# A change to a kernel

A Trainium2 kernel in raw Bass. Each change is traced through the code before it is run; then its result is given, and at the end why.

## The inputs

From the reference program:

~~~python
kernel_name = 'mk_conv_seq_d2_conv_nchw192_r2_2932e1'
~~~

The reference program's inputs, by name, type and shape:

~~~text
x: float32 [8, 96, 64, 64]
L0_conv_router_w: float32 [4, 96]
L0_conv_router_b: float32 [4]
L0_conv_fc1_w: float32 [4, 192, 96]
L0_conv_fc1_b: float32 [4, 192]
L0_conv_fc2_w: float32 [4, 96, 192]
L0_conv_fc2_b: float32 [4, 96]
L0_conv_scale: float32 [1]
L1_conv_gamma: float32 [96]
L1_conv_beta: float32 [96]
L1_conv_W_in: float32 [96, 384]
L1_conv_conv_w: float32 [192, 4]
L1_conv_conv_b: float32 [192]
L1_conv_W_xproj: float32 [192, 38]
L1_conv_W_dt: float32 [6, 192]
L1_conv_b_dt: float32 [192]
L1_conv_A_log: float32 [192, 16]
L1_conv_D: float32 [192]
L1_conv_W_out: float32 [192, 96]
~~~

## The kernel

This version passes the check below. Parts that the changes do not touch are left out, as marked.

~~~python
import concourse.bass as bass
from concourse import mybir
from contextlib import ExitStack
import numpy as np
IMGS, C, PIX = 8, 96, 4096
E, HID = 4, 192
DI, NST, RANK, TAPS = 192, 16, 6, 4
P = 128
CH = 512
NCH = PIX // CH
NT = DI * NST // P
HT = E * HID // P
# ... lines 13 to 17 left out
BODIES = 2 * NCH
LN_EPS = 1e-5
BATCH = 4
NB = NT // BATCH
# ... lines 22 to 26 left out
RING = 3
# ... lines 28 to 37 left out
def selectors():
# ... lines 39 to 47 left out
    gate = np.zeros((3 * E, HT, P), np.float32)
    for m in range(HT):
        for p in range(P):
            gate[(m * P + p) // HID::E, m, p] = 1
    return {
        "c_perm": perm.reshape(P, -1), "c_mask": mask, "c_red": red, "c_gate": gate.reshape(3 * E, -1),
# ... lines 54 to 69 stand in the diff
    def __init__(self, uses, base):
        self.at, seen = {}, [0] * WB
# ... lines 72 to 86 stand in the diff
def piece_uses(j):
# ... lines 88 to 123 stand in the diff
    f32, bf16 = mybir.dt.float32, mybir.dt.bfloat16
    ALU, ACT, AX = mybir.AluOpType, mybir.ActivationFunctionType, mybir.AxisListType
    ctx = ExitStack()
    with ctx:
        def sb(name, shape, dt=f32):
            return ctx.enter_context(nc.sbuf_tensor(name, shape, dt))
        def sem(name):
            return ctx.enter_context(nc.semaphore(name))
        def dram(name, shape):
            return nc.dram_tensor(name, shape, f32, kind="Internal").ap()
# ... lines 134 to 140 left out
        w2 = sb("w2", [P, HT, C])
# ... lines 142 to 163 left out
        wo0 = sb("wo0", [P, C])
        wo1 = sb("wo1", [P, C])
        red = sb("red", [P, GRP])
        gsel = sb("gsel", [3 * E, HT, P], bf16)
# ... lines 168 to 173 stand in the diff
        gT = sb("gT", [3 * E, CH], bf16)
        xp = sb("xp", [C, CH])
        hid = sb("hid", [P, HT, CH])
        x2p = sb("x2p", [C, CH])
        xc = sb("xc", [C, CH])
        sq = sb("sq", [C, CH])
# ... lines 180 to 187 left out
        cR = sb("cR", [P, 2, QUADS, CH])
        X = sb("X", [P, SLOTS, BATCH, CH])
        carry = sb("carry", [P, NT])
# ... lines 191 to 197 stand in the diff
        ps = [ctx.enter_context(nc.psum_tensor(f"ps{i}", [P, CH], f32)) for i in range(8)]
        p_a, p_b, p_y, p_w = ps[0:RING], ps[3], ps[4], ps[5:8]
        s_ld = sem("weights_loaded")
# ... lines 201 to 210 left out
        s_pr = [sem(f"work_bank{i}_ready") for i in range(WB)]
        s_pf = [sem(f"work_bank{i}_free") for i in range(WB)]
# ... lines 213 to 230 left out
        s_sum = sem("y_summed")
        s_ev = sem("y_evacuated")
# ... lines 233 to 235 left out
        s_win = [sem("window0_loaded"), sem("window1_loaded")]
        s_met = sem("waits_met")
        s_xp = sem("piece_loaded")
        s_sqr = sem("ln_square")
        s_rs = sem("ln_rstd")
        s_xn = sem("ln_done")
        s_x2s = sem("x2_stored")
# ... lines 243 to 248 stand in the diff
        def piece_number(img, q, rev):
# ... lines 250 to 255 stand in the diff
        def _(sp):
            def wait_alone(semaphore, value):
                sp.wait_ge(semaphore, value)
                sp.sem_inc(s_met, 1)
# ... lines 260 to 288 left out
            def store_x2(image, j, pc, u):
                bank, at = u.at["Y2"]
                wait_alone(s_pf[bank], at + 2)
                sp.dma_start(x2_d[bass.ds(image, 1), :, bass.ds(j * CH, CH)].rearrange("o c t -> (o c) t"), x2p[:, :]).then_inc(s_x2s, 16)
# ... lines 293 to 323 left out
            def load_high(b, par):
                wait_alone(s_shi, b * 32 + 64)
                for k in range(4):
                    sp.dma_start(hi[GRP * k:GRP * k + GRP, par, :, :], hi_d[par, :, :].rearrange("(x c) t -> c x t", c=GRP)).then_inc(s_hi, 16)
# ... lines 328 to 330 left out
            def pad(i):
                for start in (0, PADW - (TAPS - 1)):
                    sp.dma_start(xn_d[bass.ds(i, 1), :, start:start + TAPS - 1].rearrange("o c t -> (o c) t"), zero).then_inc(s_pad, 16)
                for k in range(PIX // 1024):
                    sp.dma_start(xn_d[bass.ds(i, 1), C:C + 1, TAPS - 1 + 1024 * k:TAPS - 1 + 1024 * (k + 1)].rearrange("o c t -> (o c) t"),
                                 one).then_inc(s_pad, 16)
            load_piece(0, 0)
            with sp.Fori(0, NCH - 1) as j:
                pad(j)
# ... lines 340 to 353 stand in the diff
            load_bc(0, 0)
            load_high(0, 0)
            def store_out(img, chunk, u):
                bank, at = u.at["OUT"]
                wait_alone(s_pf[bank], at + 2)
                sp.dma_start(A["out"][bass.ds(img, 1), :, bass.ds(chunk * CH, CH)].rearrange("o c t -> (o c) t"), xf[:, :]).then_inc(s_out, 16)
            def load_residual(img, chunk, f):
                wait_alone(s_x2s, (img + 1) * (NCH * 16) + 16)
                wait_alone(s_out, f * 16 + 16)
                sp.dma_start(xf[:, :], x2_d[bass.ds(img, 1), :, bass.ds(chunk * CH, CH)].rearrange("o c t -> (o c) t")).then_inc(s_xf, 16)
            def store_y(low, n, chunk):
                wait_alone(s_ev, n * 2 + (3 if low else 4))
                sp.dma_start(y_d[bass.ds(chunk, 1), low, :, :].rearrange("o p t -> (o p) t"), yf[:, low, :]).then_inc(s_ys[low], 16)
            def load_y(low, stored, chunk, after):
                wait_alone(s_ys[low], stored * 16 + 16)
                wait_alone(s_sum, after)
                sp.dma_start(yb[:, low, :], y_d[bass.ds(chunk, 1), low, :, :].rearrange("o p t -> (o p) t")).then_inc(s_yl[low], 16)
            def body(img, q, rev, odd, head, last, before, p0, u, even, ahead):
                fin = before == 1
                n, pc = body_number(img, q, rev, odd), piece_number(img, q, rev)
                par, nxt, j = odd, 1 - odd, q + (NCH // 2) * rev
                nimg = next_image(img)
                nrev = (rev == 1) != (last and odd == 1)
                bank, at = u.at["D1"]
                wait_alone(s_pr[bank], at + 1)
                if last and rev:
                    load_window(nimg, odd, par, (img + 1) * NCH + NCH // 2)
                elif last:
                    load_window(img, NCH - 1 - odd, par, None)
# ... lines 383 to 392 stand in the diff
                load_low(n + 1, nxt)
# ... lines 394 to 402 stand in the diff
                    store_y(1, n, chunk_of(q, rev, odd))
                if nrev:
# ... lines 405 to 421 stand in the diff
                sp.wait_ge(s_ys[k], 16 * NCH * IMGS + 16)
                sp.wait_ge(s_win[k], 16 * (IMGS * BODIES // 2 + 1))
                sp.wait_ge(s_yl[k], 16 * NCH * IMGS)
            for replicated in (s_lo, s_hi, s_b, s_c):
                sp.wait_ge(replicated, 64 * (IMGS * BODIES + 1))
        @block.tensor
        def _(pe):
            mm = nc.tensor.matmul
            pe.wait_ge(s_ld, 16 * N_LOADS)
            mm(ps[0][0:1, 0:DI + 2 * P], bet[:, :], w_in[:, :], start=True, stop=True).then_inc(s_setup_pe, 1)
            mm(ps[1][:, 0:DI], wxT[:, 0:P], wdt[:, :], start=True, stop=True).then_inc(s_setup_pe, 1)
            mm(ps[2][0:DR, 0:DI], wxT[:, P:DI], wdt[:, :], start=True, stop=True).then_inc(s_setup_pe, 1)
            for q in range(QUADS):
                last = mm(ps[3][:, NT * q:NT * q + NT], X[:, 0, 0, P * q:P * q + P], araw[:, :], start=True, stop=True)
# ... lines 436 to 438 left out
            with pe.Fori(0, IMGS) as i:
                for half in range(2):
                    pe.wait_ge(s_xl[half], i * 64 + 64)
                    pe.wait_ge(s_rc, i * 2 + half + 1)
                    for b in range(16):
                        last = mm(ps[6 + half][:, E * b:E * b + E], bR[0:C, half, b // 4, P * (b % 4):P * (b % 4) + P],
                                  wr[:, :], start=True, stop=True)
                    last.then_inc(s_rt, 1)
            def begin(u, name):
                bank, at = u.at[name]
                pe.wait_ge(s_pf[bank], at + 1)
                return p_w[bank]
            def ready(u, name, last):
                last.then_inc(s_pr[u.at[name][0]], 1)
            def gates_transposed(image, j, u):
                out = begin(u, "GT")
                for s in range(4):
                    last = mm(out[0:3 * E, P * s:P * s + P],
                              g3[:, bass.ds(image * (PIX // P) + (j * 4 + s), 1), :].rearrange("p o e -> p (o e)"),
                              identb[:, :], start=True, stop=True)
                ready(u, "GT", last)
            def hidden(m, pc, u):
                if m == 0:
                    pe.wait_ge(s_xp, pc * 16 + 16)
                ready(u, f"H{m}", mm(begin(u, f"H{m}")[:, :], w1[:, P * m:P * m + P], xp[:, :], start=True, stop=True))
            def gate_rows(m, u, gt):
                if m == 0:
                    bank, at = gt.at["GT"]
                    pe.wait_ge(s_pf[bank], at + 2)
# ... lines 468 to 483 stand in the diff
            def project(half, par, rev, u):
                out, a, m = begin(u, f"U{half}"), P * half, (P, DR)[half]
                for t in range(TAPS):
                    at = 2 * (TAPS - 1) - t if rev else t
                    last = mm(out[0:m, :], w_u[:, t, a:a + m], win[:, par, at:at + CH], start=(t == 0), stop=(t == TAPS - 1))
                ready(u, f"U{half}", last)
            def project_z(half, par, u):
# ... lines 491 to 497 stand in the diff
                    ready(u, name, mm(out[0:m, :], w_d[1][:, a:a + m], xr[1][:, par, :], start=False, stop=True))
            def y_begin(low, n, f, par):
                pe.wait_ge(s_ev, n * 2 + (2 if low else 3))
                mm(p_y[:, :], diag[low][:, :], xr[low][0:(P, DR)[low], par, :], start=True, stop=False, skip_group_check=True)
                if f is not None:
                    pe.wait_ge(s_yl[low], f * 16 + 16)
                    mm(p_y[:, :], ident[:, :], yb[:, low, :], start=False, stop=False, skip_group_check=True)
            def sum_states(n, s, par):
                pe.wait_ge(s_hc, n * NB + (s + 2))
                for j in range(BATCH):
# ... lines 508 to 543 stand in the diff
                par, nxt, j = odd, 1 - odd, q + (NCH // 2) * rev
                nrev = (rev == 1) != (last and odd == 1)
                urev = (rev == 1) != last
                nimg = next_image(img)
# ... lines 548 to 607 stand in the diff
            for credit in (*s_pf, s_bh):
                act.sem_inc(credit, 1)
            act.sem_inc(s_ev, 2)
            act.wait_ge(s_setup_pe, 3)
            A_(w_g[C:C + 1, :], ps[0][0:1, 0:DI + 2 * P], ACT.Copy).then_inc(s_setup_act, 1)
            A_(w_d[0][:, 0:DI], ps[1][:, 0:DI], ACT.Copy).then_inc(s_setup_act, 1)
            A_(w_d[1][0:DR, 0:DI], ps[2][0:DR, 0:DI], ACT.Copy).then_inc(s_setup_act, 1)
            act.wait_ge(s_gm, 1)
            A_(amat[:, :], amat[:, :], ACT.Exp).then_inc(s_setup_act, 1)
# ... lines 617 to 620 left out
            def begin(u, name):
                bank, at = u.at[name]
                act.wait_ge(s_pr[bank], at + 1)
                return p_w[bank]
            def free(u, name, ins):
                ins.then_inc(s_pf[u.at[name][0]], 1)
            def main_tables():
                nc.scalar.preload_act_table_set("natural_log_exp_and_others")
            def copy_gates(u):
                free(u, "GT", A_(gT[:, :], begin(u, "GT")[0:3 * E, :], ACT.Copy))
            def gelu(u, tiles):
# ... lines 632 to 641 stand in the diff
                bank, at = u.at["VAR"]
                act.wait_ge(s_pf[bank], at + 2)
                A_(sq[:, :], sq[:, :], ACT.Exp, scale=-0.5).then_inc(s_rs, 1)
# ... lines 645 to 663 left out
            def copy_dt(k, u, b):
                act.wait_ge(s_dtx[k], b + 1)
                free(u, f"D{k}", A_(LOG[k], p_w[u.at[f"D{k}"][0]][0:ROWS_OF[k], :], ACT.Copy))
            def copy_b(n, h, par):
                if h == 0:
                    act.wait_ge(s_b, n * 64 + 64)
                act.wait_ge(s_bh, n * HIGH + (h + 1))
                A_(p_b[:, :], bR[:, par, h, :], ACT.Copy).then_inc(s_pb, 1)
            def exp_dA(n, i, par):
# ... lines 673 to 677 left out
                _, group = tile(i)
                dt = lo[:, group - HIGH, :] if i < LOW * BATCH else hi[:, par, group, :]
                A_(p_a[i % RING][:, :], dt, ACT.Exp, scale=amat[:, column(i):column(i) + 1]).then_inc(s_exp, 1)
            def evacuate(n, low, f):
                act.wait_ge(s_ys[low], f * 16 + 16)
                act.wait_ge(s_sum, n * NB + (4 + (LOW if low else NB)))
                A_(yf[:, low, :], p_y[:, :], ACT.Copy).then_inc(s_ev, 1)
            with act.Fori(0, NCH - 1) as j:
# ... lines 686 to 697 stand in the diff
            for k in (1, 0):
                softplus_start(k, rest, 0)
                if k == 1:
                    copy_bc(rest, 0)
# ... lines 702 to 706 left out
            def body(img, q, rev, odd, head, last, before, p0, u, even, ahead):
                n, pc = body_number(img, q, rev, odd), piece_number(img, q, rev)
                par, nxt = odd, 1 - odd
                nrev = (rev == 1) != (last and odd == 1)
                for i in range(NT):
# ... lines 712 to 718 left out
                        copy_bc(u, n + 1)
                        softplus_log(1, n + 1)
                    if i == 2:
# ... lines 722 to 748 stand in the diff
                        silu_x(u, par)
# ... lines 750 to 758 stand in the diff
            dve.sem_inc(s_scan, 8)
            dve.sem_inc(s_rc, 2)
            step = [0]
            def link(ins):
                step[0] += 1
                ins.then_inc(s_cst, 1)
# ... lines 765 to 770 stand in the diff
            link(V.tensor_scalar(w2[:, :, :], w2[:, :, :], scl[:, :], None, ALU.mult))
            link(V.tensor_scalar(b2f[:, :], b2f[:, :], scl[0:3 * E, :], None, ALU.mult))
            link(V.tensor_copy(b2s[:, 0, :], b2f[:, :]))
            link(V.tensor_tensor(b2r[:, :], b2f[:, :], b2s[:, 0, :], ALU.subtract))
            link(V.tensor_copy(b2s[:, 1, :], b2r[:, :]))
# ... lines 776 to 836 left out
            def begin(u, name):
                bank, at = u.at[name]
                dve.wait_ge(s_pr[bank], at + 1)
                return p_w[bank]
            def free(u, name, ins):
                ins.then_inc(s_pf[u.at[name][0]], 1)
            def gate_hidden(m, u):
# ... lines 844 to 858 stand in the diff
            def make_dt(k, u, b, par):
                v = p_w[u.at[f"D{k}"][0]][0:ROWS_OF[k], :]
                dve.wait_ge(s_sp[k], b * 3 + 3)
                V.scalar_tensor_tensor(v, v, 0.0, LOG[k], op0=ALU.max, op1=ALU.add).then_inc(s_dt[k], 1)
                dve.wait_ge(s_dt[k], b + 1)
                V.tensor_tensor(DTX[k], v, xr[k][0:ROWS_OF[k], par, :], ALU.mult).then_inc(s_dtx[k], 1)
# ... lines 865 to 872 left out
            def scan(n, i, rev, par, head):
                s, j = divmod(i, BATCH)
                if j == 0:
# ... lines 876 to 879 left out
                    if not head:
                        dve.wait_ge(s_carry, n * NB + (s + 2 - NB))
                dve.wait_ge(s_exp, n * NT + (i + 1))
                a, h = p_a[i % RING][:, :], X[:, slot(par, s), j, :]
                if rev:
                    a, h = a[:, ::-1], h[:, ::-1]
# ... lines 886 to 907 stand in the diff
                fin = before == 1
                n, pc = body_number(img, q, rev, odd), piece_number(img, q, rev)
                par, nxt = odd, 1 - odd
# ... lines 911 to 940 stand in the diff
            pool.sem_inc(s_hc, 1)
            pool.sem_inc(s_xn, 1)
            pool.sem_inc(s_carry, 1)
            def normalise(pc):
                pool.wait_ge(s_rs, pc + 1)
                pool.wait_ge(s_xns, pc * 16 + 16)
                G.tensor_tensor(xnp[:, :], xc[:, :], sq[:, :], ALU.mult).then_inc(s_xn, 1)
# ... lines 948 to 952 left out
                x = X[:, slot(par, s), :, :]
                return x.rearrange("p (b a) t -> p b a t", a=2) if s < LOW else x
            def times_b(n, s, par):
# ... lines 956 to 963 stand in the diff
                if s == 0:
                    pool.wait_ge(s_c, n * 64 + 64)
                pool.wait_ge(s_scan, n * NT + (BATCH * (s + 1) + 8))
                pool.sem_inc(s_seen, 1)
                G.tensor_copy(carry[:, BATCH * s:BATCH * s + BATCH], X[:, slot(par, s), :, 0 if rev else CH - 1]).then_inc(s_carry, 1)
                pool.wait_ge(s_carry, n * NB + (s + 2))
                G.tensor_tensor(batch(par, s), batch(par, s), quads(cR, par, s), ALU.mult).then_inc(s_hc, 1)
# ... lines 971 to 974 left out
            def body(img, q, rev, odd, head, last, before, p0, u, even, ahead):
                n, pc = body_number(img, q, rev, odd), piece_number(img, q, rev)
                par, nxt = odd, 1 - odd
                for s in range(4):
                    times_c(n, s, par, rev)
                    if s == 1 and not odd:
                        normalise(pc - 1)
                times_b(n + 1, 0, nxt)
# ... lines 983 to 991 stand in the diff
    return np.concatenate([rows[:end - DR], low, low])
def kernel(**inputs):
# ... lines 994 to 1022 left out
    arrays, A = {}, {}
# ... lines 1024 to 1026 left out
        A[name] = nc.dram_tensor(f"in_{name}", v.shape, mybir.dt.from_np(v.dtype), kind="ExternalInput").ap()
# ... lines 1028 to 1031 left out
~~~

## The check

Each version is built for the chip and then run in the instruction-level simulator with its race detector on. The run must end, and the outputs must be finite and agree with the reference within bounds. A version can fail by a data race, a semaphore race, a deadlock, NaN or inf, wrong values, a read of memory that it has not written, or a refusal by the build. The simulator fills memory that was never written with NaN and refuses most reads of bytes that still belong to an earlier tile.

## Change 1, to the kernel above

~~~diff
--- before.py
+++ after.py
@@ -54,16 +54,18 @@
         "c_ident": np.eye(P, dtype=np.float32), "c_mean": np.full((C, C), 1.0 / C, np.float32),
     }
 WB = 3
-D_BANKS = ([("D1", 1), ("D0", 2)], [("D1", 0), ("D0", 1)])
+D_BANKS = [("D1", 2), ("D0", 1)]
+Y_BANK = 0
 def bank_uses(odd, next_rev, fin):
     if odd:
-        out = [("OUT", 0)] if fin else []
+        out = [("OUT", 1)] if fin else []
         z = [("Z0", 1), ("Z1", 2)] if next_rev else []
-        return (D_BANKS[1] + [("H3", 2)] + out + [("H4", 1), ("H5", 0), ("G3", 2), ("G4", 1), ("Y2", 0), ("G5", 2), ("U0", 1), ("U1", 2)] + z)
-    out = [("OUT", 1)] if fin else []
-    z = [("Z0", 1), ("Z1", 2)] if next_rev else []
-    return (D_BANKS[0] + [("GT", 0), ("MU", 0), ("VAR", 0)] + out
-            + [("H0", 2), ("H1", 0), ("H2", 1), ("G0", 2), ("G1", 0), ("G2", 1), ("U0", 2), ("U1", 0)] + z)
+        return (D_BANKS + [("Y2", Y_BANK), ("H3", 2), ("H4", 1), ("H5", 2), ("G3", 1), ("G4", 2)] + out
+                + [("G5", 2), ("U0", 1), ("U1", 2)] + z)
+    out = [("OUT", 2)] if fin else []
+    z = [("Z0", 2), ("Z1", 1)] if next_rev else []
+    return (D_BANKS + [("MU", 0), ("VAR", 0), ("GT", 0), ("H0", 2), ("H1", 1), ("H2", 0)] + out
+            + [("G0", 1), ("G1", 0), ("G2", 2), ("U0", 1), ("U1", 0)] + z)
 def count(uses, bank):
     return sum(b == bank for _, b in uses)
 class Uses:
@@ -72,15 +74,18 @@
         for name, bank in uses:
             self.at[name] = (bank, base[bank] + seen[bank])
             seen[bank] += 1
-PRO_MOE = ([("GT", 2)] + [(f"H{m}", m % 3) for m in range(HT)] + [(f"G{m}", 1 - m % 2) for m in range(HT)] + [("Y2", 2)])
-PRO_PIECE = PRO_MOE + [("MU", 2), ("VAR", 2)]
-PRO_U = [("U0", 0), ("U1", 1)]
-PRO_D = [("D1", 1), ("D0", 0)]
-PRO = [count(PRO_PIECE, i) * (NCH - 1) + count(PRO_MOE, i) + 2 * count(PRO_U, i) + count(PRO_D, i) for i in range(WB)]
+        if "Y2" not in self.at:
+            self.at["Y2"] = (Y_BANK, base[Y_BANK] - 1)
+PRO_PIECE = ([("GT", 2)] + [(f"H{m}", m % 3) for m in range(HT)] + [(f"G{m}", 1 - m % 2) for m in range(HT)]
+             + [("Y2", 2), ("MU", 2), ("VAR", 2)])
+PRO_U = [("U0", 1), ("U1", 2)]
+PRO_D = [("D1", 2), ("D0", 1)]
+PRO_LAST = [("GT", 2)] + [(f"H{m}", m % 3) for m in range(HT)] + [(f"G{m}", 1 + m % 2) for m in range(HT)] + [("Y2", Y_BANK)]
+PRO = [count(PRO_PIECE, i) * (NCH - 1) + count(PRO_LAST, i) + 2 * count(PRO_U, i) + count(PRO_D, i) for i in range(WB)]
 def prologue_uses():
-    at = [count(PRO_PIECE, i) * (NCH - 1) + count(PRO_MOE, i) for i in range(WB)]
+    at = [count(PRO_PIECE, i) * (NCH - 1) for i in range(WB)]
     out = []
-    for uses in (PRO_U, PRO_U, PRO_D, D_BANKS[0]):
+    for uses in (PRO_LAST, PRO_U, PRO_U, PRO_D, D_BANKS):
         out.append(Uses(uses, at))
         at = [at[i] + count(uses, i) for i in range(WB)]
     return out
@@ -88,36 +93,44 @@
     return Uses(PRO_PIECE, [j * count(PRO_PIECE, i) for i in range(WB)])
 def kinds():
     half = NCH // 2
-    return [(0, 0, 1, False, None), (0, 1, half - 2, False, 0), (0, half - 1, 1, True, 0),
+    return [(0, 0, 1, False, 1), (0, 1, half - 2, False, 0), (0, half - 1, 1, True, 0),
             (1, 0, 1, False, 0), (1, 1, half - 2, False, 1), (1, half - 1, 1, True, 1)]
 def pair_uses(run):
     rev, _, _, last, before = run
     return (bank_uses(False, rev == 1, before == 1), bank_uses(True, (rev == 1) != last, rev == 1))
-TAIL = [("OUT", 0)]
-PER_IMAGE = [sum(n * (count(a, i) + count(b, i)) for run in kinds() for n in [run[2]] for a, b in [pair_uses(run)])
-             + count(TAIL, i) for i in range(WB)]
-def bodies(eng, body, tail):
-    with eng.Fori(0, IMGS) as img:
-        start = [PRO[i] + img * PER_IMAGE[i] for i in range(WB)]
-        for run in kinds():
-            rev, p0, pairs, last, before = run
-            even, odd = pair_uses(run)
-            per = [count(even, i) + count(odd, i) for i in range(WB)]
-            def pair(q):
-                base = [start[i] + (q - p0) * per[i] for i in range(WB)]
-                first = Uses(even, base)
-                base = [base[i] + count(even, i) for i in range(WB)]
-                second = Uses(odd, base)
-                base = [base[i] + count(odd, i) for i in range(WB)]
-                body(img, q, rev, 0, p0 == 0, last, before, p0, first, first, second)
-                body(img, q, rev, 1, False, last, rev, p0, second, first, Uses(D_BANKS[0], base))
-            if pairs > 1:
-                with eng.Fori(p0, p0 + pairs) as q:
-                    pair(q)
-            else:
-                pair(p0)
-            start = [start[i] + pairs * per[i] for i in range(WB)]
-        tail(img, Uses(TAIL, start))
+def fills(run, i):
+    even, odd = pair_uses(run)
+    return run[2] * (count(even, i) + count(odd, i))
+PER_IMAGE = [sum(fills(run, i) for run in kinds()) for i in range(WB)]
+def bodies(eng, body):
+    def go(img, run, start):
+        rev, p0, pairs, last, before = run
+        even, odd = pair_uses(run)
+        per = [count(even, i) + count(odd, i) for i in range(WB)]
+        def pair(q):
+            base = [start[i] + (q - p0) * per[i] for i in range(WB)]
+            first = Uses(even, base)
+            base = [base[i] + count(even, i) for i in range(WB)]
+            second = Uses(odd, base)
+            base = [base[i] + count(odd, i) for i in range(WB)]
+            body(img, q, rev, 0, p0 == 0, last, before, p0, first, first, second)
+            body(img, q, rev, 1, False, last, rev, p0, second, first, Uses(D_BANKS, base))
+        if pairs > 1:
+            with eng.Fori(p0, p0 + pairs) as q:
+                pair(q)
+        else:
+            pair(p0)
+        return [start[i] + fills(run, i) for i in range(WB)]
+    opening, rest = kinds()[0], kinds()[1:]
+    start = go(0, (*opening[:4], None), PRO)
+    with eng.Fori(0, IMGS - 1) as img:
+        at = [start[i] + img * PER_IMAGE[i] for i in range(WB)]
+        for run in rest:
+            at = go(img, run, at)
+        go(img + 1, opening, at)
+    at = [start[i] + (IMGS - 1) * PER_IMAGE[i] for i in range(WB)]
+    for run in rest:
+        at = go(IMGS - 1, run, at)
 def chunk_of(q, rev, odd):
     return (NCH - 1 - odd) - q * 2 if rev else q * 2 + odd
 def moe_mamba(nc, A):
@@ -168,6 +181,7 @@
         ident = sb("ident", [P, P])
         identb = sb("identb", [P, P], bf16)
         mean = sb("mean", [C, C])
+        centre = sb("centre", [C, C])
         konst = sb("konst", [P, 1])
         EPS = konst[:, 0:1]
         g3 = sb("g3", [P, BLK, 3 * E], bf16)
@@ -191,7 +205,7 @@
         yf = sb("yf", [P, 2, CH])
         yb = sb("yb", [P, 2, CH])
         yr0 = sb("yr0", [P, CH])
-        yr1 = sb("yr1", [P, CH])
+        yr1 = sb("yr1", [P, 2, CH])
         sz0 = sb("sz0", [P, 2, CH])
         sz1 = sb("sz1", [P, 2, CH])
         xf = sb("xf", [C, CH])
@@ -243,6 +257,7 @@
         s_xns = sem("xn_stored")
         s_xf = sem("residual_loaded")
         s_out = sem("out_stored")
+        s_tail = sem("last_chunk")
         block = ctx.enter_context(nc.Block())
         def body_number(img, q, rev, odd):
             return img * BODIES + q * 2 + (NCH * rev + odd)
@@ -250,6 +265,10 @@
             return NCH + img * NCH + q + (NCH // 2) * rev
         def piece_before(img, j):
             return (img, NCH - 1) if isinstance(j, int) and j == 0 else (next_image(img), j - 1)
+        def finished(img, q, rev, odd):
+            if rev:
+                return img, chunk_of(q, rev, odd) + 1, img * NCH + q * 2 + odd - 1
+            return img - 1, 0, img * NCH - 1
         def next_image(img):
             return (img + 1) % IMGS
         @block.sync
@@ -340,14 +359,14 @@
                 store_x2(0, j, j, piece_uses(j))
                 load_piece(0, j + 1)
                 store_xn(0, j, j)
-            last = NCH - 1
-            pad(last)
-            store_x2(0, last, last, piece_uses(last))
+            pad(NCH - 1)
+            last_piece, _, _, rest, _ = prologue_uses()
+            bank, at = last_piece.at["G5"]
+            sp.wait_ge(s_pr[bank], at + 1)
             load_piece(1, 0)
             sp.wait_ge(s_pad, 16 * (2 + PIX // 1024) * IMGS)
             for c in range(2):
                 load_window(0, c, c, NCH - 1)
-            rest = prologue_uses()[2]
             store_low(0, rest)
             store_high(0, rest)
             load_low(0, 0)
@@ -383,10 +402,10 @@
                 else:
                     load_window(img, chunk_of(q, rev, odd) + (-2 if rev else 2), par, None if rev else (img + 1) * NCH - (p0 == 0))
                 if fin:
-                    load_residual(img, chunk_of(q, rev, odd) + 1, img * NCH + q * 2 + odd - 1)
+                    load_residual(*finished(img, q, rev, odd))
+                if not odd:
+                    store_x2(*piece_before(img, j), pc - 1, u)
                 store_low(nxt, u)
-                if before == 0:
-                    store_y(0, n - 1, NCH - 1 if rev else q * 2 + odd - 1)
                 if rev:
                     load_y(0, (img + 1) * NCH, chunk_of(q, rev, odd), n * NB + 2)
                 wait_alone(s_exp, n * NT + LOW * BATCH)
@@ -394,9 +413,11 @@
                 wait_alone(s_hc, n * NB + 1)
                 load_bc(n + 1, nxt)
                 store_high(nxt, u)
+                if before == 0:
+                    store_y(0, n - 1, NCH - 1 if rev else q * 2 + odd - 1)
+                load_high(n + 1, nxt)
                 if fin:
-                    store_out(img, chunk_of(q, rev, odd) + 1, u)
-                load_high(n + 1, nxt)
+                    store_out(*finished(img, q, rev, odd)[:2], u)
                 if not odd:
                     store_xn(*piece_before(img, j), pc - 1)
                 if not rev:
@@ -405,17 +426,18 @@
                     following = NCH - 1 if not rev else chunk_of(q, rev, odd) - 1
                     load_y(1, (img + 1) * NCH, following, n * NB + 5)
                 if odd:
-                    store_x2(nimg, j, pc, u)
+                    bank, at = u.at["H5"]
+                    wait_alone(s_pr[bank], at + 1)
                     if last and rev:
                         load_piece((img + 2) % IMGS, 0)
                     else:
                         load_piece(nimg, j + 1)
-            def tail(img, u):
-                load_residual(img, 0, img * NCH + (NCH - 1))
-                store_out(img, 0, u)
-            bodies(sp, body, tail)
+            bodies(sp, body)
+            load_residual(IMGS - 1, 0, IMGS * NCH - 1)
+            sp.wait_ge(s_tail, 2)
+            sp.dma_start(A["out"][IMGS - 1, :, 0:CH], xf[:, :]).then_inc(s_out, 16)
             sp.wait_ge(s_out, 16 * IMGS * NCH + 16)
-            sp.wait_ge(s_x2s, 16 * NCH * (IMGS + 1) + 16)
+            sp.wait_ge(s_x2s, 16 * NCH * (IMGS + 1))
             sp.wait_ge(s_xns, 16 * NCH * (IMGS + 1))
             sp.wait_ge(s_xp, 16 * NCH * (IMGS + 1) + 16)
             for k in range(2):
@@ -468,16 +490,17 @@
                 ready(u, f"G{m}", mm(begin(u, f"G{m}")[:, :], gsel[:, m, :], gT[:, :], start=True, stop=True))
             def expert_out(m, u, gu):
                 if m == 0:
-                    begin(u, "Y2")
-                bank, at = gu.at[f"G{m}"]
-                pe.wait_ge(s_pf[bank], at + 2)
-                mm(p_w[u.at["Y2"][0]][0:C, :], w2[:, m, :], hid[:, m, :], start=(m == 0), stop=False)
+                    mm(begin(u, "Y2")[0:C, :], ident[0:C, 0:C], xp[:, :], start=True, stop=False)
+                if gu is not None:
+                    bank, at = gu.at[f"G{m}"]
+                    pe.wait_ge(s_pf[bank], at + 2)
+                mm(p_w[u.at["Y2"][0]][0:C, :], w2[:, m, :], hid[:, m, :], start=False, stop=False)
             def expert_bias(u):
                 for s in range(3):
                     last = mm(p_w[u.at["Y2"][0]][0:C, :], b2s[:, s, :], gT[:, :], start=False, stop=(s == 2))
                 ready(u, "Y2", last)
             def ln_mean(u):
-                ready(u, "MU", mm(begin(u, "MU")[0:C, :], mean[:, :], x2p[:, :], start=True, stop=True))
+                ready(u, "MU", mm(begin(u, "MU")[0:C, :], centre[:, :], x2p[:, :], start=True, stop=True))
             def ln_var(pc, u):
                 pe.wait_ge(s_sqr, pc + 1)
                 ready(u, "VAR", mm(begin(u, "VAR")[0:C, :], mean[:, :], sq[:, :], start=True, stop=True))
@@ -491,7 +514,9 @@
                 a = DI + P * half
                 ready(u, f"Z{half}", mm(begin(u, f"Z{half}")[:, :], w_g[:, a:a + P], win[:, par, TAPS - 1:TAPS - 1 + CH],
                                         start=True, stop=True))
-            def project_dt(par, u):
+            def project_dt(par, x, u):
+                bank, at = x.at["U1"]
+                pe.wait_ge(s_pf[bank], at + 2)
                 outs = begin(u, "D1"), begin(u, "D0")
                 for out, name, a, m in ((outs[0], "D1", P, DR + BC), (outs[1], "D0", 0, P)):
                     mm(out[0:m, :], w_d[0][:, a:a + m], xr[0][:, par, :], start=True, stop=False)
@@ -508,36 +533,44 @@
                     last = mm(p_y[GRP * j:GRP * j + GRP, :], red[:, :], X[:, slot(par, s), j, :], start=False,
                               stop=(s in (LOW - 1, NB - 1)), skip_group_check=True)
                 last.then_inc(s_sum, 1)
-            def finish(u, n):
+            def finish(u, n, f, par):
                 pe.wait_ge(s_ev, n * 2 + 4)
-                out = begin(u, "OUT")
-                mm(out[0:C, :], wo0[:, :], yr0[:, :], start=True, stop=False)
-                ready(u, "OUT", mm(out[0:C, :], wo1[:, :], yr1[:, :], start=False, stop=True))
-            def piece(j, u):
+                pe.wait_ge(s_xf, f * 16 + 16)
+                out = begin(u, "OUT") if u is not None else p_b
+                mm(out[0:C, :], ident[0:C, 0:C], xf[:, :], start=True, stop=False)
+                mm(out[0:C, :], wo0[:, :], yr0[:, :], start=False, stop=False)
+                last = mm(out[0:C, :], wo1[:, :], yr1[:, par, :], start=False, stop=True)
+                if u is not None:
+                    ready(u, "OUT", last)
+                else:
+                    last.then_inc(s_tail, 1)
+            def piece(j, u, experts):
                 gates_transposed(0, j, u)
                 for m in range(HT):
                     hidden(m, j, u)
                 for m in range(2):
                     gate_rows(m, u, u)
-                for m in range(HT):
+                for m in range(experts):
                     expert_out(m, u, u)
                     if m + 2 < HT:
                         gate_rows(m + 2, u, u)
-                expert_bias(u)
             pe.wait_ge(s_ready, 1)
             with pe.Fori(0, NCH - 1) as j:
                 u = piece_uses(j)
-                piece(j, u)
+                piece(j, u, HT)
+                expert_bias(u)
                 ln_mean(u)
                 ln_var(j, u)
-            piece(NCH - 1, piece_uses(NCH - 1))
-            first, second, rest, ahead = prologue_uses()
+            last_piece, first, second, rest, following = prologue_uses()
+            piece(NCH - 1, last_piece, HT - 1)
+            bank, at = last_piece.at[f"G{HT - 1}"]
+            pe.wait_ge(s_pf[bank], at + 2)
             for par, u in ((0, first), (1, second)):
                 pe.wait_ge(s_win[par], 16)
                 for half in range(2):
                     project(half, par, 0, u)
-            project_dt(0, rest)
-            project_dt(1, ahead)
+            project_dt(0, first, rest)
+            project_dt(1, second, following)
             def body(img, q, rev, odd, head, last, before, p0, u, even, ahead):
                 fin = before == 1
                 n, pc = body_number(img, q, rev, odd), piece_number(img, q, rev)
@@ -548,60 +581,67 @@
                 f = img * NCH + q * 2 + odd if rev else None
                 windows = (img * (BODIES // 2) + q + ((NCH // 2) * rev + 2)) * 16
                 if odd:
+                    for m in range(3):
+                        expert_out(m, u, even)
                     hidden(3, pc, u)
                 else:
-                    gates_transposed(nimg, j, u)
+                    expert_out(5, u, None)
+                    expert_bias(u)
                     ln_mean(u)
                 if before is not None:
                     sum_states(n - 1, NB - 1, nxt)
+                if odd:
+                    hidden(4, pc, u)
+                else:
+                    ln_var(pc - 1, u)
+                    hidden(0, pc, u)
+                    hidden(1, pc, u)
                 y_begin(1, n, f, par)
                 if not odd:
-                    ln_var(pc - 1, u)
+                    gates_transposed(nimg, j, u)
+                    hidden(2, pc, u)
                 sum_states(n, 0, par)
-                if fin:
-                    finish(u, n - 1)
+                sum_states(n, 1, par)
                 if odd:
-                    hidden(4, pc, u)
                     hidden(5, pc, u)
-                    sum_states(n, 1, par)
                     gate_rows(3, u, even)
                     gate_rows(4, u, even)
-                    for m in range(3):
-                        expert_out(m, u, even)
                     y_begin(0, n, f, par)
+                    if fin:
+                        finish(u, n - 1, finished(img, q, rev, odd)[2], nxt)
                     gate_rows(5, u, even)
-                else:
-                    for m in range(3):
-                        hidden(m, pc, u)
-                    sum_states(n, 1, par)
-                    for m in range(3):
-                        gate_rows(m, u, even)
-                    y_begin(0, n, f, par)
-                pe.wait_ge(s_win[par], windows)
-                project(0, par, urev, u)
-                sum_states(n, 2, par)
-                project(1, par, urev, u)
-                if odd:
+                    sum_states(n, 2, par)
+                    pe.wait_ge(s_win[par], windows)
+                    project(0, par, urev, u)
+                    project(1, par, urev, u)
                     expert_out(3, u, u)
+                    if nrev:
+                        project_z(0, nxt, u)
+                        project_z(1, nxt, u)
                     expert_out(4, u, u)
-                if nrev:
-                    project_z(0, nxt, u)
-                if odd:
-                    if nrev:
-                        project_z(1, nxt, u)
-                    expert_out(5, u, u)
-                    expert_bias(u)
                     sum_states(n, 3, par)
                 else:
+                    if fin:
+                        finish(u, n - 1, finished(img, q, rev, odd)[2], nxt)
+                    gate_rows(0, u, even)
+                    gate_rows(1, u, even)
+                    y_begin(0, n, f, par)
+                    gate_rows(2, u, even)
+                    pe.wait_ge(s_win[par], windows)
+                    project(0, par, urev, u)
+                    sum_states(n, 2, par)
+                    project(1, par, urev, u)
+                    if nrev:
+                        project_z(0, nxt, u)
                     sum_states(n, 3, par)
                     if nrev:
                         project_z(1, nxt, u)
-                project_dt(par, ahead)
+                project_dt(par, u, ahead)
                 sum_states(n, 4, par)
-            def tail(img, u):
-                sum_states((img + 1) * BODIES - 1, NB - 1, 1)
-                finish(u, (img + 1) * BODIES - 1)
-            bodies(pe, body, tail)
+            bodies(pe, body)
+            final = IMGS * BODIES - 1
+            sum_states(final, NB - 1, 1)
+            finish(None, final, IMGS * NCH - 1, 1)
         @block.scalar
         def _(act):
             A_ = nc.scalar.activation
@@ -632,10 +672,17 @@
                 for m in tiles:
                     free(u, f"H{m}", A_(hid[:, m, :], begin(u, f"H{m}")[:, :], ACT.Gelu, bias=b1[:, m:m + 1]))
                 main_tables()
-            def ln_square(u, pc):
-                bank, at = u.at["MU"]
-                act.wait_ge(s_pf[bank], at + 2)
-                A_(sq[:, :], xc[:, :], ACT.Square).then_inc(s_sqr, 1)
+            def copy_x2(u, pc):
+                out = begin(u, "Y2")
+                act.wait_ge(s_x2s, pc * 16 + 16)
+                free(u, "Y2", A_(x2p[:, :], out[0:C, :], ACT.Copy))
+            def ln_centred(u, pc):
+                out = begin(u, "MU")
+                act.wait_ge(s_xn, pc + 1)
+                A_(sq[:, :], out[0:C, :], ACT.Square).then_inc(s_sqr, 1)
+                free(u, "MU", A_(xc[:, :], out[0:C, :], ACT.Copy))
+            def copy_out(u):
+                free(u, "OUT", A_(xf[:, :], begin(u, "OUT")[0:C, :], ACT.Copy))
             def ln_rstd(u, pc):
                 out = begin(u, "VAR")
                 free(u, "VAR", A_(sq[:, :], out[0:C, :], ACT.Ln, bias=EPS[0:C, :]))
@@ -686,12 +733,12 @@
                 u = piece_uses(j)
                 copy_gates(u)
                 gelu(u, range(HT))
-                ln_square(u, j)
+                copy_x2(u, j)
+                ln_centred(u, j)
                 ln_rstd(u, j)
-            u = piece_uses(NCH - 1)
-            copy_gates(u)
-            gelu(u, range(HT))
-            first, second, rest, _ = prologue_uses()
+            last_piece, first, second, rest, _ = prologue_uses()
+            copy_gates(last_piece)
+            gelu(last_piece, range(HT))
             silu_x(first, 0)
             silu_x(second, 1)
             main_tables()
@@ -722,27 +769,31 @@
                         softplus_start(0, u, n + 1)
                     if i == 3:
                         softplus_log(0, n + 1)
-                        if not odd:
-                            copy_gates(u)
+                    if i == 4 and not odd:
+                        copy_x2(u, pc - 1)
                     if i == 5:
                         copy_dt(1, u, n + 1)
                         copy_b(n, 0, par)
-                    if i == 6:
+                    if i == 7 and not odd:
+                        ln_centred(u, pc - 1)
+                    if i == 8:
+                        copy_dt(0, u, n + 1)
+                        copy_b(n, 1, par)
+                    if i == 9:
                         if before == 0:
                             evacuate(n - 1, 0, img * NCH + (NCH - 1 if rev else q * 2 + odd - 1))
                         if not odd:
-                            ln_square(u, pc - 1)
-                    if i == 8:
-                        copy_dt(0, u, n + 1)
-                        copy_b(n, 1, par)
-                    if i == 9 and not odd:
-                        ln_rstd(u, pc - 1)
+                            ln_rstd(u, pc - 1)
                     if i == 11:
+                        if not odd:
+                            copy_gates(u)
                         gelu(u, range(3, 6) if odd else range(3))
                     if i == 12:
                         copy_b(n, 2, par)
                     if i == 13 and not rev:
                         evacuate(n, 1, img * NCH + q * 2 + odd)
+                    if i == (16 if odd else 14) and before == 1:
+                        copy_out(u)
                     if i == 16:
                         copy_b(n, 3, par)
                     if i == (20 if odd else 19):
@@ -750,9 +801,9 @@
                         if nrev:
                             silu_z(u, nxt)
                         main_tables()
-            def tail(img, u):
-                pass
-            bodies(act, body, tail)
+            bodies(act, body)
+            act.wait_ge(s_tail, 1)
+            A_(xf[:, :], p_b[0:C, :], ACT.Copy).then_inc(s_tail, 1)
         @block.vector
         def _(dve):
             V = nc.vector
@@ -765,6 +816,7 @@
                 dve.wait_ge(s_cst, step[0])
             dve.wait_ge(s_ld, 16 * N_LOADS)
             link(V.memset(konst[:, 0:1], LN_EPS))
+            link(V.tensor_tensor(centre[:, :], ident[0:C, 0:C], mean[:, :], ALU.subtract))
             link(V.tensor_copy(gsel[:, 0:4, :], hid[0:3 * E, 1, :].rearrange("p (r c) -> p r c", r=4)))
             link(V.tensor_copy(gsel[:, 4:6, :], hid[0:3 * E, 2, 0:2 * P].rearrange("p (r c) -> p r c", r=2)))
             link(V.tensor_copy(identb[:, :], ident[:, :]))
@@ -844,15 +896,6 @@
                 bank, at = u.at[f"H{m}"]
                 dve.wait_ge(s_pf[bank], at + 2)
                 free(u, f"G{m}", V.tensor_tensor(hid[:, m, :], begin(u, f"G{m}")[:, :], hid[:, m, :], ALU.mult))
-            def residual(u, pc):
-                out = begin(u, "Y2")
-                dve.wait_ge(s_xp, pc * 16 + 16)
-                dve.wait_ge(s_x2s, pc * 16 + 16)
-                free(u, "Y2", V.tensor_tensor(x2p[:, :], out[0:C, :], xp[:, :], ALU.add))
-            def centre(u, pc):
-                out = begin(u, "MU")
-                dve.wait_ge(s_xn, pc + 1)
-                free(u, "MU", V.scalar_tensor_tensor(xc[:, :], out[0:C, :], -1.0, x2p[:, :], op0=ALU.mult, op1=ALU.add))
             LOG = (S[:, 0, :], S[0:DR, 2, :])
             DTX = (S[:, 1, :], S[DR:P, 2, :])
             ROWS_OF = (P, DR)
@@ -886,22 +929,14 @@
                 V.tensor_tensor_scan(h, a, h, 0.0 if head else carry[:, i:i + 1], ALU.mult, ALU.add).then_inc(s_scan, 1)
             def gate_y(n, low, zpar):
                 dve.wait_ge(s_sum, n * NB + (4 + (LOW if low else NB)))
-                V.tensor_tensor((yr1 if low else yr0)[:, :], p_y[:, :], (sz1 if low else sz0)[:, zpar, :], ALU.mult).then_inc(s_ev, 1)
-            def add_residual(u, f):
-                out = begin(u, "OUT")
-                dve.wait_ge(s_xf, f * 16 + 16)
-                free(u, "OUT", V.tensor_tensor(xf[:, :], out[0:C, :], xf[:, :], ALU.add))
+                V.tensor_tensor(yr1[:, zpar, :] if low else yr0[:, :], p_y[:, :], (sz1 if low else sz0)[:, zpar, :], ALU.mult).then_inc(s_ev, 1)
             with dve.Fori(0, NCH - 1) as j:
                 u = piece_uses(j)
                 for m in range(HT):
                     gate_hidden(m, u)
-                residual(u, j)
-                centre(u, j)
-            u = piece_uses(NCH - 1)
+            last_piece, _, _, rest, _ = prologue_uses()
             for m in range(HT):
-                gate_hidden(m, u)
-            residual(u, NCH - 1)
-            rest = prologue_uses()[2]
+                gate_hidden(m, last_piece)
             for k in (1, 0):
                 make_dt(k, rest, 0, 0)
             def body(img, q, rev, odd, head, last, before, p0, u, even, ahead):
@@ -911,30 +946,22 @@
                 for i in range(NT):
                     if i == 4:
                         make_dt(1, u, n + 1, nxt)
-                    if i == 5 and not odd:
-                        centre(u, pc - 1)
-                    if i == 6 and fin:
-                        gate_y(n - 1, False, nxt)
                     if i == 7:
                         make_dt(0, u, n + 1, nxt)
-                    if i == 10 and fin:
-                        add_residual(u, img * NCH + q * 2 + odd - 1)
+                    if i == 9 and fin:
+                        gate_y(n - 1, False, nxt)
                     if i == 13 and rev:
                         gate_y(n, True, par)
                     if odd:
-                        if i in (13, 14, 16):
-                            gate_hidden(3 + (13, 14, 16).index(i), u)
+                        if i in (13, 14, 17):
+                            gate_hidden(3 + (13, 14, 17).index(i), u)
                     elif i in (14, 16, 17):
                         gate_hidden((14, 16, 17).index(i), u)
                     if i in (7, 11, 15, 19):
                         times_b(n, i // 4 - 1, par)
-                    if i == 23 and odd:
-                        residual(u, pc)
                     scan(n, i, rev, par, head)
-            def tail(img, u):
-                gate_y((img + 1) * BODIES - 1, False, 1)
-                add_residual(u, img * NCH + (NCH - 1))
-            bodies(dve, body, tail)
+            bodies(dve, body)
+            gate_y(IMGS * BODIES - 1, False, 1)
         @block.gpsimd
         def _(pool):
             G = nc.gpsimd
@@ -956,8 +983,7 @@
                 if s == 0:
                     pool.wait_ge(s_lo, n * 64 + 64)
                     pool.wait_ge(s_b, n * 64 + 64)
-                if not isinstance(n, int):
-                    pool.wait_ge(s_sum, n * NB + (s + 1))
+                pool.wait_ge(s_sum, n * NB + (s + 1))
                 G.tensor_tensor(batch(par, s), lo[:, LOW:2 * LOW, :].unsqueeze(1).to_broadcast([P, 2, 2, CH]),
                                 quads(bR, par, s), ALU.mult).then_inc(s_bl, 1)
             def times_c(n, s, par, rev):
@@ -983,9 +1009,7 @@
                 times_c(n, 4, par, rev)
                 times_b(n + 1, 1, nxt)
                 times_c(n, 5, par, rev)
-            def tail(img, u):
-                pass
-            bodies(pool, body, tail)
+            bodies(pool, body)
 N_LOADS = 30
 def low_layout(rows, end):
     low = rows[end - DR:end]
~~~

### Trace

1. Hunks in order.
- Tables: `D_BANKS` becomes (D1 on 2, D0 on 1). Y2 sits on bank 0, opened in the odd body and closed in the next even one. `PRO_LAST` is new.
- `Uses`, `bodies`: a Y2 fallback at `base[0] - 1`. The opening pair of image 0 is peeled, the per-image tail goes, and the last image is unrolled.
- Buffers: `centre` [96,96] is new and `yr1` gains a parity. `s_tail` and `finished` are new.
- SP: `store_x2` moves to even bodies, the xp reload waits on H5, `store_y(0, ...)` moves after `store_high`, `load_high` goes ahead of `store_out`, and the last chunk is stored through `s_tail`.
- PE: the residuals are added by `ident` matmuls, `centre` is used for MU, `project_dt` waits on U1, and the body is reordered.
- ACT: `copy_x2`, `ln_centred` and `copy_out` replace DVE work.
- DVE: `residual`, `centre()` and `add_residual` are gone. `gate_y` is at i == 9.
- Pool: the `s_sum` wait in `times_b` becomes unconditional.

2. Is bank order kept? Even list by bank: 0 has MU, VAR, GT, H2, G1, U1; 1 has D0, H1, G0, U0, Z1; 2 has D1, H0, OUT, G2, Z0. PE issues MU, VAR, H0, H1, GT, H2, OUT, G0, G1, G2, U0, U1, Z0, Z1, which agrees on every bank. Odd PE order is Y2, H3, H4, H5, G3, G4, OUT, G5, U0, U1, Z0, Z1, equal to the list.

3. Is the fallback number right? In an odd body only Y2 uses bank 0, so the next even base[0] - 1 is its number. In `PRO_LAST` bank 0 carries H0, H3, Y2, and later prologue uses touch banks 1 and 2 only. The number matches. No other matmul enters bank 0 between `start=True` and `expert_bias`, so its written-bits are not cleared midway.

4. `expert_out(5, u, None)` drops its wait. hid[:,5] is written by the DVE's G5 step. G5 and the following U1 share bank 2, and `begin(u, "U1")` waits for G5's free on the same PE queue. In the prologue the explicit `pe.wait_ge(s_pf[bank], at + 2)` does it.

5. Removed DVE waits. `residual` waited on s_xp and s_x2s. xp is now read by PE after `hidden(0)`, which waited on s_xp, and `copy_x2` keeps the s_x2s wait. The xp reload waits for H5 ready. The identity matmul precedes H5 on PE, where the Trainium skill's TensorE page says matmuls complete in program order. The s_xn wait survives in `ln_centred`.

6. x2 count: 7 prologue stores + 64 even-body stores = 71. A credit of 16 plus 71 * 16 is 16 * 72, the new final wait 16 * 8 * 9. It agrees.

7. `yr1` parity: `gate_y(n, True, par)` writes yr1[par] while `finish` for n-1 reads yr1[nxt], so the halves are disjoint. The next write of yr1[nxt] waits on a sum that PE issues after `finish`.

8. `finished`: rev, q=0, odd=1 gives chunk 7 with f = 8*img. q=3, odd=1 gives chunk 1 with f = 8*img + 6. The next image's opening gives chunk 0 with f = 8*img' - 1. The sequence is continuous.

9. SP's moved `store_y`. Does every wait that needs this store still come after it? New body order: `store_low(nxt, u)`; `if rev: load_y(0, (img + 1) * NCH, chunk_of(q, rev, odd), n * NB + 2)`; `wait_alone(s_exp, ...)`; `load_bc`; `store_high`; then `if before == 0: store_y(0, n - 1, NCH - 1 if rev else q * 2 + odd - 1)`. Formerly `store_y` stood before that `load_y`.

10. Count for image 0. `load_y` executes `wait_alone(s_ys[low], stored * 16 + 16)` with stored = 8, so s_ys[0] >= 144. The start credit is in left-out lines. It follows from `evacuate`, which waits `f * 16 + 16` with f=0 before any store, and from the final wait `16 * NCH * IMGS + 16` after 64 stores: 16. A larger credit would void evacuate's protection of yf.

11. Stores into y_d[.,0] before the reverse sweep. The opening even body has before None: none. Opening odd: chunk 0. q=1: chunks 1 and 2. q=2: 3 and 4. q=3: 5 and 6. That makes seven, so s_ys[0] = 16 + 112 = 128. The eighth, chunk 7, belongs to the reverse body q=0, odd=0, where before=0 and n-1 is forward chunk 7.

12. In that same body (n=8) rev=1, so SP first meets `load_y(0, 8, 7, 50)`. It waits for 144 while s_ys[0] is at most 128. The only increment left in image 0 is the completion of `store_y(0, 7, 7)`, which is later in SP's own program. The load even names chunk 7, the very chunk not yet stored. Could another engine supply it? `.then_inc(s_ys[low], 16)` appears only in SP's `store_y`; the low=1 store increments s_ys[1]. SP waits for ever.

13. Do the other engines end regardless? SP never reaches `load_bc`, `store_high` or `load_high` for n=9. Pool's `times_c(9, 0)` waits `s_c` and PE waits `s_yl[0]` in `y_begin(0, 8, ...)`. All stall. The stall is at body 8 of image 0 and depends on no timing.

14. Remaining places. `load_high` ahead of `store_out` is harmless: its data comes from `store_high` just before. Centring: `centre` is I - mean, symmetric, so as lhsT it yields x - mean. ACT's writes to xc and x2p are SBUF outputs from PSUM and legal. Pool's `times_b(0, s)` waits s_sum >= 1 and 2. The credit implied by `n * NB + (4 + LOW)` is 4, though its line is left out.

15. Weighing: the bank tables, the Y2 carry-over and the counts hold on the printed lines. The moved `store_y` makes SP wait on its own later store in the first reverse body, on every schedule. Nothing earlier was found to fail. The forecast is a deadlock.

Verdict before the run: it deadlocks (chance of passing: 4 in 100).

### Result

The version deadlocked.

~~~text
DeadlockException: Deadlock detected!
simulate(): machine quiescent with 11 timeline(s) still parked — deadlock:
  Core 0: SP waits for an instruction of its own.
  The program has branches, so an instruction said to be still to come may never run.
  Core 0: SP is stuck at I-888 (EventSemaphore, just before kernel.py:389): forward_y_high_stored (Sem141) is 128 and must be >= 144. SP I-494 (DMACopy, kernel.py:385) adds 16 on each pass of its loop, and SP is stuck in that loop at I-888; 10 more instructions would add to it.
  Core 0: PE is stuck at I-3943 (Matmult, kernel.py:529): forward_y_high_loaded (Sem143) is 0 and must be >= 16. SP I-895 (DMACopy, kernel.py:389) would add 16, but comes 3 instructions after I-888, where SP is stuck; 11 more instructions would add to it.
  Core 0: ACT is stuck at I-7916 (Activation, kernel.py:727): h_ready (Sem135) is 217 and must be >= 218. DVE I-11468 (TensorScalarPtr, kernel.py:929) adds 1 on each pass of its loop, and DVE is stuck in that loop at I-12420; 527 more instructions would add to it.
  Core 0: DVE is stuck at I-12420 (TensorTensor, kernel.py:898): work_bank2_ready (Sem114) is 90 and must be >= 91. PE I-3223 (Matmult, kernel.py:485) adds 1 on each pass of its loop, and PE is stuck in t
~~~

## Trying a fix

Step 12 found it: `forward_y_high_stored` at 128 against 144 is `load_y(0, ...)` ahead of SP's own `store_y(0, ...)`. Moving the load behind the late store suffices and keeps the change's order. `store_y(1, ...)` already precedes `load_y(1, ...)`. The cut message adds only dependent stalls.

~~~diff
--- before.py
+++ after.py
@@ -407,6 +407,4 @@
                     store_x2(*piece_before(img, j), pc - 1, u)
                 store_low(nxt, u)
-                if rev:
-                    load_y(0, (img + 1) * NCH, chunk_of(q, rev, odd), n * NB + 2)
                 wait_alone(s_exp, n * NT + LOW * BATCH)
                 load_low(n + 1, nxt)
@@ -416,4 +414,6 @@
                 if before == 0:
                     store_y(0, n - 1, NCH - 1 if rev else q * 2 + odd - 1)
+                if rev:
+                    load_y(0, (img + 1) * NCH, chunk_of(q, rev, odd), n * NB + 2)
                 load_high(n + 1, nxt)
                 if fin:
~~~

The eighth store is now issued before the wait for 144, and its `s_ev` count comes from `evacuate` at i == 9, ahead of `y_begin(0, ...)`. The new risk is that `load_bc` or `store_high`, now before the load, might need that matmul. Their visible waits concern earlier sums or D0, though their bodies are left out. The reverse bodies, with `finish` and `copy_out`, have never run and could hide a second fault. Chance of passing: 77 in 100.

The patched version passed the check.

The pass confirms the order of SP's store and load, on the simulator; the patched version was not run on a chip. "The reverse bodies ... have never run" is false: body 8 had begun. The patch orders more than needed. In an image's other seven reverse bodies, no `store_y(0, ...)` precedes the moved load, which gives up its issue ahead of the `s_exp` wait. The bodies of `load_bc` and `store_high` are left out. The only wait printed directly before them is `wait_alone(s_hc, n * NB + 1)`, on the products of Pool's `times_c`, so "earlier sums or D0" does not follow from the printed lines.

## Why change 1 failed

The rule comes from the code: a queue cannot pass a wait whose missing increment is its own later instruction. In the original kernel `store_y` stood before `load_y`, so the chunk was on its way before the wait for it.

A chip would hang too, though that was not run: no other printed line increments `s_ys[0]` after its starting value. The Trainium skill's hang-debugging page lists unsatisfiable semaphore waits as a cause of hangs.

The trace in hindsight. The forecast was right. Steps 9 to 12 hold and decided it. Step 13's PE stall in `y_begin(0, 8, ...)` is confirmed by the message. Its Pool stall is not shown in the printed part, and step 13 names the wrong place for it: by the code Pool stops sooner, in `times_b(n + 1, 0, nxt)` of body 8, whose `pool.wait_ge(s_lo, n * 64 + 64)` needs the `load_low(n + 1, nxt)` that SP never reaches. This does not change the forecast.

Step 10 inferred the starting 16 from printed waits because the crediting line is left out; the message's count fits it. Step 14 inferred the `s_sum` credit in the same way. The patched version's pass supports the closed checks on bank tables, Y2, `yr1` and `finished`, since its repair leaves them unchanged.

To carry over. When instructions on one queue change places, take every wait of that queue on a count that the queue's own instructions raise, and check that enough increments are issued before the wait or come from another queue. Look most closely where a sweep turns round and a load needs the chunk just produced.
